# A change to a kernel

A Trainium2 kernel in raw Bass. Each change is traced through the code before it is run; then its result is given, and at the end why.

## The kernel

This version passes the check below. Parts that the changes do not touch are left out, as marked.

~~~python
import concourse.bass as bass
from concourse import mybir
from contextlib import ExitStack
F32 = mybir.dt.float32
F16 = mybir.dt.float16
BF16 = mybir.dt.bfloat16
I32 = mybir.dt.int32
ALU = mybir.AluOpType
ACT = mybir.ActivationFunctionType
AX = mybir.AxisListType
B, T, D = 4, 1024, 512
P = 128
NC = D // P
Q = 32
NJ = P // Q
G4 = 4 * D
NG = 4 * NC
TB = T // P
U = 8
UB = U * B
ROUNDS = T // U
XCOLS = T * B
V = 4
VB = V * B
BETWEEN = 3
SUMS = NC * B
# ... lines 27 to 32 stand in the diff
H_SCALE = 2.0 ** 7
W_TOP = 2.0 ** 13
BIG = 3.0e38
class Sems:
    def __init__(self, nc, ctx, prefix, names):
        self.h = {n: ctx.enter_context(nc.semaphore(prefix + n)) for n in names.split()}
    def __getitem__(self, n):
        return self.h[n]
def in_chip_order():
    at = 0
    for chunk, gate, n in RUNS:
        yield at, slice(gate, gate + n), slice(chunk, chunk + NF)
        at += n * NF
def load_weight(dst, src, sp, sem, chunks=range(NC)):
    v = src.rearrange("(k p) (g m) -> p k g m", p=P, g=4)
    for k in chunks:
        for at, gates, units in in_chip_order():
# ... lines 50 to 59 stand in the diff
        w = [m.scratch[:, 2 * PART * D + i * T:2 * PART * D + (i + 1) * T] for i in range(8)]
        ax, pi, dd = w[0:4], w[4:6], w[6:8]
# ... lines 62 to 65 left out
        block = ctx.enter_context(nc.Block())
        def col(k, n):
            return sm[:, k * n_tiles + n:k * n_tiles + n + 1]
        def xt(n):
# ... lines 70 to 72 left out
        def _(sp):
            for k in range(B * TB // PART):
# ... lines 75 to 79 left out
                if k == 1:
                    with nc.allow_non_contiguous_dma(reason="small vectors, features to partitions"):
                        for c in range(NC):
# ... lines 83 to 89 stand in the diff
            pool.wait_ge(s["id0"], 1)
            nc.gpsimd.affine_select(out=m.ident[:], in_=m.ident[:], compare_op=ALU.not_equal, fill=1.0,
                                    base=0, pattern=[[-1, P]], channel_multiplier=1).then_inc(s["id0"], 1)
            nc.gpsimd.memset(m.eps[:], 1e-8)
            nc.gpsimd.memset(m.xa_all[:, NC * XCOLS:], 0.0).then_inc(s["one"], 1)
# ... lines 95 to 100 left out
                    nc.gpsimd.tensor_tensor(dd[n % 2], mk[:, n % 2, 0:T], mk[:, n % 2, 1:T + 1], ALU.subtract).then_inc(s["hot"], 1)
# ... lines 102 to 104 left out
                    nc.gpsimd.tensor_tensor(xt(n), xt(n), gm[:, n % 2, :], ALU.mult).then_inc(s["upd"], 1)
# ... lines 106 to 152 left out
        def _(dve):
# ... lines 154 to 157 left out
            def reciprocal(n):
                dve.wait_ge(s["absd"], n + 1)
                nc.vector.reciprocal(col(1, n), col(0, n)).then_inc(s["recl"], 1)
                dve.wait_ge(s["recl"], n + 1)
                nc.vector.tensor_scalar(col(2, n), col(1, n), 2.0, None, ALU.mult).then_inc(s["recs"], 1)
# ... lines 163 to 178 left out
                nc.vector.scalar_tensor_tensor(col(6, n), mk[:, n % 2, T:T + 1], BIG, col(5, n), ALU.mult, ALU.add).then_inc(s["gate2"], 1)
# ... lines 180 to 182 left out
                nc.vector.tensor_scalar(gm[:, n % 2, :], ax[n % 4], col(6, n), 1.0, ALU.is_ge, ALU.add).then_inc(s["msk"], 1)
            dve.wait_ge(s["cond"], 16 * NC)
            for i in range(n_tiles + 3):
                b, c = divmod(i, NC)
                if c == 0 and b < B:
                    for n in range(b * TB, (b + 1) * TB, 2):
                        dve.wait_ge(s["tp"], n + 1)
                        dst, src = out_of(n)
# ... lines 191 to 194 left out
                    cumulate(i - 2)
                if 1 <= i <= n_tiles:
# ... lines 197 to 207 stand in the diff
        M = NF * B
        H = sbt("H", [P, V, NC, Q], F16)
        HH = sbt("HH", [P, 2, V, NC * B])
        XC = sbt("XC", [P, NC, VB])
        SXB = sbt("SXB", [P, NC, VB])
        XH = sbt("XH", [P, 2, NC, Q], F16)
# ... lines 214 to 218 left out
        CS = sbt("CS", [P, NC, B])
        one_sig = sbt("one_sig", [P, 1])
        low, one_less, em = sbt("low", [P, 1]), sbt("one_less", [P, 1]), sbt("em", [P, 1])
        amaxk = sbt("amaxk", [P, 2 * NC])
        sums = sbt("sums", [P, SUMS])
        amax, amaxall = sbt("amax", [P, 2]), sbt("amaxall", [P, 2])
        usual_i = sbt("usual_i", [P, 1], I32)
        root, e2, rcp, rcpm, sc, sch, sx, common, inv, half_inv = (
            sbt(n, [P, 1]) for n in ("root", "e2", "rcp", "rcpm", "sc", "sch", "sx", "common", "inv", "half_inv"))
        class Half:
            def __init__(self, name, chunk):
                at = 0 if chunk == 0 else GA
                self.ks = range(chunk, chunk + NF)
                self.chunks = slice(chunk, chunk + NF)
                self.cols = slice(chunk * B, (chunk + NF) * B)
                self.banks = [pst(f"P{name}{i}") for i in range(2)]
                self.at, self.gif, self.o = at, (at, at + 3 * NF), (at + 3 * NF, at + 4 * NF)
                pre, state = pst("PRE" + name), sbt("GB" + name, [P, 6 * M])
                self.pre_gif, self.pre_o = (pre[:, 0:3 * M], None) if chunk == 0 else (pre[:, M:4 * M], None)
                self.pre = pre
                blocks = state[:].rearrange("p (n m) -> p n m", m=M)
# ... lines 240 to 248 stand in the diff
        wx_sb, stage, w16, wx16, junk = weights
        xt = x_all[:, 0:NC * XCOLS].rearrange("p (c n) -> p c n", c=NC)
        xt_ahead = x_all[:, 2 * VB:2 * VB + NC * XCOLS].rearrange("p (c n) -> p c n", c=NC)
        block = ctx.enter_context(nc.Block())
        tile_cols = lambda w, k, j, lo, hi: w[:, k, :].rearrange("p (gc j i) -> p gc j i", j=NJ, i=Q)[:, lo:hi, j, :]
# ... lines 254 to 265 stand in the diff
                v = b.rearrange("(g c j i) -> j g c i", g=4, j=NJ, i=Q)
                for at, gates, units in in_chip_order():
                    for g in range(gates.start, gates.stop):
                        here = (at + (g - gates.start) * NF) * Q
                        sp.dma_start(BF[:, here:here + NF * Q].rearrange("p (c i) -> p c i", c=NF),
                                     v[:, g, units, :]).then_inc(s["bias"], 16)
            sp.wait_ge(s["br0"], 1)
            for part in range(3):
# ... lines 274 to 284 stand in the diff
                by_step = lambda a: a.rearrange("p c (u b) -> p c u b", b=B)
                hi, lo = parts(XH[:, buf])[:, :, :, 0, :], parts(XH[:, buf])[:, :, :, 1, :]
                nc.gpsimd.tensor_tensor(XC[:], x, SXB[:], ALU.mult).then_inc(s["xscaled"], 1)
                nc.gpsimd.tensor_tensor(hi, by_step(x), by_step(SXB[:]), ALU.mult).then_inc(s["xhi"], 1)
                pool.wait_ge(s["xscaled"], n)
                pool.wait_ge(s["xhi"], n)
# ... lines 291 to 296 stand in the diff
            for k in range(NC):
                pool.wait_ge(s["amaxk"], k + 1)
                nc.gpsimd.tensor_scalar(g_cols(stage, k), g_cols(stage, k), 2.0, None, ALU.mult).then_inc(s["dbl"], 1)
            for k in range(NC):
                pool.wait_ge(s["amaxk"], NC + k + 1)
# ... lines 302 to 313 stand in the diff
                    pool.wait_ge(s["xh"], pool.snap(r * 2 + (v + 2)))
                    parts_of_x(xt_ahead[:, :, bass.ds(r * UB + v * VB, VB)], v, pool.snap(r * 2 + (v + 3)))
                    ready = pool.snap(r * U + (v * V + V + 1))
                    pool.wait_ge(s["h_a"], ready)
# ... lines 318 to 323 stand in the diff
            def bias_product(half, buf):
                for j in range(NJ):
                    nc.tensor.matmul(half.banks[buf][Q * j:Q * (j + 1), 0:GA * Q], ONES[:], BR[:, j, half_cols(half)],
                                     start=True, stop=False, skip_group_check=True)
            def x_product(half, buf, k, part):
                for j in range(NJ):
                    last = nc.tensor.matmul(half.banks[buf][Q * j:Q * (j + 1), 0:GA * Q], XH[:, buf, k, :],
                                            wx16[:, k, part, j, half_cols(half)], start=False, stop=False, skip_group_check=True)
                return last
            def h_product(half, buf, u, k, part):
                rows = 2 * B * (u + 1)
                for j in range(NJ):
                    last = nc.tensor.matmul(half.banks[buf][Q * j:Q * j + rows, 0:GA * Q], H[:, u, k, 0:rows],
                                            w16[:, part, k, j, half_cols(half)], start=False,
                                            stop=(k == NC - 1 and part == 1), skip_group_check=True)
                return last
            x_order = [(half, k, part) for half in (first, second) for k in range(NC) for part in range(2)]
# ... lines 341 to 346 stand in the diff
            bias_product(second, 0)
            wh_arrived(pe)
            pe.wait_ge(s["dbl"], NC)
            pe.wait_ge(s["cond"], 1)
            for k in range(NC):
                for half in (first, second):
                    for j in range(NJ):
                        last = nc.tensor.matmul(half.banks[0][Q * j:Q * j + B, 0:GA * Q], CS[:, k, :],
                                                tile_cols(stage, k, j, half.at, half.at + GA),
                                                start=False, stop=False, skip_group_check=True)
                last.then_inc(s["cond"], 1)
            pe.wait_ge(s["hi"], 2 * NC)
            pe.wait_ge(s["lo"], 2 * NC)
            pe.wait_ge(s["xh"], 1)
# ... lines 361 to 367 stand in the diff
                        pe.wait_ge(s["h_a"], now)
                        for k, part in of_first:
# ... lines 370 to 373 left out
                        for k, part in of_second:
                            last = h_product(first, v, u, k, part)
                        last.then_inc(s["gates_a"], 1)
                        for k, part in rest + of_second:
                            last = h_product(second, v, u, k, part)
                        last.then_inc(s["gates_b"], 1)
                        if u == 0:
                            pe.wait_ge(s["xh"], pe.snap(r * 2 + (v + 2)))
                            bias_product(first, 1 - v)
                            bias_product(second, 1 - v)
                        for half, k, part in x_order[4 * u:4 * u + 4]:
# ... lines 385 to 390 stand in the diff
                piece = slice(n * T, (n + 1) * T)
                if n >= 8:
                    act.wait_ge(s["sq"], n - 7)
                nc.scalar.activation(junk[:, n % 8, :], x_all[:, piece], ACT.Square, accum_out=sums[:, n:n + 1]).then_inc(s["sq"], 1)
            act.wait_ge(s["amaxall"], 1)
# ... lines 396 to 399 left out
            for k in range(NC):
                act.wait_ge(s["dbl"], k + 1)
                for j in range(NJ):
                    last = nc.scalar.activation(w16[:, 0, k, j, :].rearrange("p (gc i) -> p gc i", i=Q),
                                                tile_cols(stage, k, j, 0, NG), ACT.Copy, scale=sch[:])
                last.then_inc(s["hi"], 1)
            for k in range(NC):
                act.wait_ge(s["dbl"], NC + k + 1)
                act.wait_ge(s["lo"], k + 1)
                act.wait_ge(s["cond"], k + 2)
                for j in range(NJ):
# ... lines 411 to 419 stand in the diff
                        nc.scalar.activation(first.tanhs, first.pre_gif.rearrange("p (n m) -> p n m", n=3), ACT.Tanh,
                                             scale=half_scale).then_inc(s["g_a"], 1)
                        act.wait_ge(s["pre_b"], now)
                        nc.scalar.activation(first.sig_o[:], first.pre_o, ACT.Sigmoid, scale=scale)
                        act.wait_ge(s["c_a"], now)
                        nc.scalar.activation(first.tanh_c, first.c, ACT.Tanh, scale=0.5).then_inc(s["tc_a"], 1)
                        nc.scalar.activation(second.tanhs, second.pre_gif.rearrange("p (n m) -> p n m", n=3), ACT.Tanh,
                                             scale=half_scale).then_inc(s["g_b"], 1)
                        act.wait_ge(s["preo_b"], now)
# ... lines 429 to 434 stand in the diff
                steps(1.0 / (W_TOP * H_SCALE), 0.5 / (W_TOP * H_SCALE))
            with act.Else():
                steps(inv[:], half_inv[:])
        @block.vector
        def _(dve):
# ... lines 440 to 445 left out
                nc.vector.tensor_reduce(amaxk[:, k:k + 1], stage[:, k, :], AX.X, ALU.max, apply_absolute_value=True).then_inc(s["amaxk"], 1)
            for k in range(NC):
                nc.vector.tensor_reduce(amaxk[:, NC + k:NC + k + 1], wx_sb[:, k, :], AX.X, ALU.max, apply_absolute_value=True).then_inc(s["amaxk"], 1)
            dve.wait_ge(s["amaxk"], 2 * NC)
            nc.vector.tensor_reduce(amax[:, 0:1], amaxk[:], AX.X, ALU.max, apply_absolute_value=True).then_inc(s["amax"], 1)
            dve.wait_ge(s["sq"], SUMS)
            nc.vector.tensor_reduce(amax[:, 1:2], sums[:], AX.X, ALU.max, apply_absolute_value=True).then_inc(s["amax"], 1)
            dve.wait_ge(s["bias"], 16 * 8)
            g_bias = BF[:].rearrange("p (h n) -> p h n", h=2)[:, :, 0:NF * Q]
            nc.vector.tensor_scalar(g_bias, g_bias, 2.0, None, ALU.mult).then_inc(s["biasd"], 1)
            dve.wait_ge(s["amaxall"], 1)
            nc.vector.tensor_scalar(e2[:].bitcast(I32), amaxall[:, 0:1].bitcast(I32), 0x7F800000, None, ALU.bitwise_and).then_inc(s["exponent"], 1)
            dve.wait_ge(s["exponent"], 1)
            nc.vector.tensor_scalar(e2[:], e2[:], 2.0 ** -80, 2.0 ** 80, ALU.max, ALU.min).then_inc(s["exponent"], 1)
            dve.wait_ge(s["exponent"], 2)
            nc.vector.tensor_scalar(low[:], e2[:], USUAL[0], None, ALU.is_ge).then_inc(s["exponent"], 1)
            dve.wait_ge(s["exponent"], 3)
            nc.vector.scalar_tensor_tensor(low[:], e2[:], USUAL[1], low[:], ALU.is_le, ALU.mult).then_inc(s["exponent"], 1)
            nc.vector.tensor_scalar(one_less[:], e2[:], -1.0, 1.0, ALU.mult, ALU.add).then_inc(s["exponent"], 1)
            dve.wait_ge(s["exponent"], 5)
            nc.vector.scalar_tensor_tensor(e2[:], one_less[:], low[:], e2[:], ALU.mult, ALU.add).then_inc(s["exponent"], 1)
            dve.wait_ge(s["root"], 1)
            nc.vector.tensor_scalar(em[:].bitcast(I32), root[:].bitcast(I32), 0x7F800000, None, ALU.bitwise_and).then_inc(s["exponent"], 1)
            dve.wait_ge(s["exponent"], 7)
            nc.vector.tensor_scalar(em[:], em[:], H_SCALE, 2.0 ** 40, ALU.max, ALU.min).then_inc(s["exponent"], 1)
            dve.wait_ge(s["exponent"], 8)
            nc.vector.scalar_tensor_tensor(low[:], em[:], H_SCALE, low[:], ALU.is_le, ALU.mult).then_inc(s["exponent"], 1)
# ... lines 473 to 475 left out
            nc.vector.tensor_copy(usual_i[:], low[:]).then_inc(s["usual"], 1)
            nc.vector.tensor_scalar(sc[:], rcp[:], W_TOP, None, ALU.mult).then_inc(s["prep"], 1)
            nc.vector.tensor_scalar(sx[:], rcpm[:], H_SCALE * H_SCALE, None, ALU.mult).then_inc(s["prep"], 1)
            nc.vector.tensor_scalar(sch[:], rcpm[:], rcp[:], W_TOP * H_SCALE, ALU.mult, ALU.mult).then_inc(s["prep"], 1)
            nc.vector.tensor_scalar(common[:], rcpm[:], rcp[:], W_TOP * H_SCALE * H_SCALE, ALU.mult, ALU.mult).then_inc(s["prep"], 1)
            nc.vector.tensor_scalar(inv[:], em[:], e2[:], 1.0 / (W_TOP * H_SCALE * H_SCALE), ALU.mult, ALU.mult).then_inc(s["prep"], 1)
            nc.vector.tensor_scalar(half_inv[:], em[:], e2[:], 0.5 / (W_TOP * H_SCALE * H_SCALE), ALU.mult, ALU.mult).then_inc(s["prep"], 1)
# ... lines 483 to 486 left out
            nc.vector.tensor_scalar(SXB[:], SXB[:], sx[:], None, ALU.mult).then_inc(s["sxb"], 1)
            dve.wait_ge(s["biasd"], 1)
            nc.vector.tensor_scalar(BF[:], BF[:], common[0:NJ, :], None, ALU.mult).then_inc(s["biasd"], 1)
            dve.wait_ge(s["biasd"], 2)
            nc.vector.tensor_copy(BP[:, 0, :], BF[:]).then_inc(s["biasd"], 1)
            dve.wait_ge(s["biasd"], 3)
            nc.vector.tensor_tensor(BF[:], BF[:], BP[:, 0, :], ALU.subtract).then_inc(s["biasd"], 1)
            dve.wait_ge(s["biasd"], 4)
            nc.vector.tensor_copy(BP[:, 1, :], BF[:]).then_inc(s["biasd"], 1)
            dve.wait_ge(s["biasd"], 5)
            nc.vector.tensor_tensor(BP[:, 2, :], BF[:], BP[:, 1, :], ALU.subtract).then_inc(s["biasd"], 1)
# ... lines 498 to 528 left out
            def high_h(half, u):
                return nc.vector.scalar_tensor_tensor(next_h(half, u)[:, :, 0:B], by_unit(half.sig_o[:]), H_SCALE, by_unit(half.tanh_c),
                                                      ALU.mult, ALU.mult)
            def low_h(half, v, u):
# ... lines 533 to 544 stand in the diff
                        dve.wait_ge(s["tr_a"], now)
                        both_parts(first.pre_gif, u, first.gif).then_inc(s["pre_a"], 1)
                        dve.wait_ge(s["gates_b"], now)
                        transposed(second, v, second.gif).then_inc(s["tr_b"], 1)
# ... lines 549 to 563 left out
                        low_h(first, v, u).then_inc(s["h_a"], 1)
                        dve.wait_ge(s["pr_b"], now)
                        new_c(second).then_inc(s["c_b"], 1)
                        dve.wait_ge(s["tc_b"], now)
                        whole_h(second, v, u)
# ... lines 569 to 613 stand in the diff
        def _(pool):
            nc.gpsimd.memset(pad, 0.0)
            for q in range(NC * B):
                c, b = divmod(q, B)
                pool.wait_ge(s["sum"], q + 1)
# ... lines 619 to 696 stand in the diff
                nc.vector.tensor_tensor_scan(row(lr(c), b), running, ni, 0.0, ALU.mult, ALU.add).then_inc(s["hid"], 1)
                dve.wait_ge(s["hid"], q + 1)
# ... lines 699 to 705 stand in the diff
        tp = [ctx.enter_context(nc.psum_tensor(f"s_tp{i}", [P, 512], F32)) for i in range(8)]
        xo = m.xa_all[:, 0:B * TB * D].rearrange("p (n d) -> p n d", d=D)
        block = ctx.enter_context(nc.Block())
        @block.tensor
        def _(pe):
            for n in range(B * TB):
# ... lines 712 to 714 left out
                for c in range(NC):
                    src = m.xb[:, c, 0:XCOLS].rearrange("p (t b) -> p b t", b=B)[:, b, tb * P:(tb + 1) * P]
                    last = nc.tensor.transpose(tp[n % 8][:, c * P:(c + 1) * P], src, m.ident[:])
# ... lines 718 to 736 left out
class Memory:
    def __init__(self, nc, ctx):
        sbt = lambda n, shape: ctx.enter_context(nc.sbuf_tensor(n, shape, F32))
        self.xa_all = sbt("xa", [P, NC * XCOLS + XTAIL])
        self.xb_all = sbt("xb", [P, NC * XCOLS + XTAIL])
        self.scratch = sbt("scratch", [P, 14 * T])
        self.xa = self.xa_all[:, 0:NC * XCOLS].rearrange("p (c n) -> p c n", c=NC)
        self.xb = self.xb_all[:, 0:NC * XCOLS].rearrange("p (c n) -> p c n", c=NC)
        self.ident = sbt("ident", [P, P])
        self.cond = sbt("cond", [P, NC, B])
        self.bias2 = sbt("bias2", [P, 3, NC])
        self.eps = sbt("eps", [P, 1])
        self.one = sbt("one", [P, 1])
# ... lines 750 to 755 stand in the diff
        parts = self.scratch[:, 0:half].bitcast(F16).rearrange("p (s k j n) -> p s k j n", s=2, k=NC, j=NJ)
        x_parts = fp32[1].rearrange("p k n -> p (k n)").bitcast(F16).rearrange("p (k s j n) -> p k s j n", s=2, k=NC, j=NJ)
        return fp32 + [parts, x_parts, self.scratch[:, 0:8 * T].rearrange("p (n t) -> p n t", n=8)]
# ... lines 759 to 773 stand in the diff
        'L2_cond_b_i', 'L2_cond_W_h', 'L2_cond_b_h', 'L3_cond_Wx', 'L3_cond_Wh', 'L3_cond_b']
# ... lines 775 to 789 left out
~~~

## The check

Each version is built for the chip and then run in the instruction-level simulator with its race detector on. The run must end, and the outputs must be finite and agree with the reference within bounds. A version can fail by a data race, a semaphore race, a deadlock, NaN or inf, wrong values, a read of memory that it has not written, or a refusal by the build. The simulator fills memory that was never written with NaN and refuses most reads of bytes that still belong to an earlier tile. The race detector takes semaphore waits and drains, with what follows from them, as order. Queue order serves between TensorE's matmuls and transposes, except in the row-tile case below; on another engine it does not order a compute instruction's write after an earlier compute instruction's read, whatever the distance. It also counts as data races, when nothing orders them, two engines on one PSUM bank and 32-partition quadrant, reads included; two matmuls from different row tiles of one tiling mode into one bank and quadrant; and two Pool instructions in which different Q7 cores both read or both write the same 16 partitions, the cores being counted from each operand's start partition. A wait on an engine's compute instruction covers its earlier compute instructions. Most reads of SBUF or PSUM bytes last written under another tensor's name are refused, padding included.

## Change 1, to the kernel above

~~~diff
--- before.py
+++ after.py
@@ -27,6 +27,12 @@
 PREP = 6
 XTAIL = 2 * UB
 NF = NC // 2
+AHEAD = V
+AB = P
+LATE = T * B // AB - 1
+RPB = AB // UB
+EARLY = LATE - 2
+GATES_AT = ((0, 2), (0, 3), (1, 0))
 RUNS = ((0, 3, 1), (0, 0, 3), (NF, 3, 1), (NF, 0, 3))
 GA = NG // 2
 USUAL = (2.0 ** -6, 1.0)
@@ -50,10 +56,10 @@
             n = (gates.stop - gates.start) * NF
             sp.dma_start(dst[:, k, at * P:(at + n) * P].rearrange("p (g m) -> p g m", m=NF * P),
                          v[:, k, gates, units.start * P:units.stop * P]).then_inc(sem, 16)
-def load_and_sparsify(nc, m, x, cond, lstm_loads):
+def load_and_sparsify(nc, m, x, cond, lstm_loads, small):
     with ExitStack() as ctx:
         s = Sems(nc, ctx, "a_", "x0 x1 cond weights id0 tp cpv cps one absd recs recl expd thd zs cum le "
-                                "hot gat gate2 msk upd recp")
+                                "hot gat gate2 msk upd recp small")
         tp = [ctx.enter_context(nc.psum_tensor(f"tp{i}", [P, 512], F32)) for i in range(8)]
         PART = 4
         ring = m.scratch[:, 0:2 * PART * D].rearrange("p (n d) -> p n d", d=D)
@@ -83,7 +89,11 @@
                             sp.dma_start(m.cond[:, c, :], cond[:, c * P:(c + 1) * P].rearrange("b p -> p b")).then_inc(s["cond"], 16)
             for dst, src in lstm_loads:
                 load_weight(dst, src, sp, s["weights"])
+            with nc.allow_non_contiguous_dma(reason="small vectors, features to partitions"):
+                for dst, src in small:
+                    sp.dma_start(dst, src).then_inc(s["small"], 16)
             sp.wait_ge(s["weights"], 16 * len(RUNS) * NC * len(lstm_loads))
+            sp.wait_ge(s["small"], 16 * len(small))
         @block.gpsimd
         def _(pool):
             nc.gpsimd.memset(m.ident[:], 0.0).then_inc(s["id0"], 1)
@@ -197,11 +207,11 @@
                     reciprocal_pi(i - 1)
                 if i >= 3:
                     mask(i - 3)
-def lstm(nc, m, tag, x_all, weights, wh, b, wh_there, also_load=()):
+def lstm(nc, m, tag, x_all, weights, wh, b, wh_there, front=None):
     with ExitStack() as ctx:
         s = Sems(nc, ctx, tag, "bias biasd biasp exponent usual sxb xh xscaled xhi xw sq vmax root prep zero br0 ones amaxk amax amaxall cond dbl hi lo next "
                                "gates_a tr_a pre_a g_a pr_a c_a tc_a hi_a h_a "
-                               "gates_b tr_b to_b pre_b preo_b g_b pr_b c_b tc_b hi_b h_b xadd "
+                               "z chunk fic fi1 gsum rec inorm ninfo stored tw cw gates_b tr_b to_b pre_b preo_b g_b pr_b c_b tc_b hi_b h_b xadd "
                                + " ".join(f"wh{k}" for k in range(wh_there, NC)))
         sbt = lambda n, shape, dt=F32: ctx.enter_context(nc.sbuf_tensor(tag + n, shape, dt))
         pst = lambda n: ctx.enter_context(nc.psum_tensor(tag + n, [P, 512], F32))
@@ -240,9 +250,15 @@
                 self.tanhs = state[:].rearrange("p (n two m) -> p n two m", two=2, m=M)[:, :, 0, :]
                 self.i_f, self.g_c, self.c = self.tanhs[:, 1:3, :], blocks[:, 0:2, :], blocks[:, 1, :]
                 self.products = sbt("PR" + name, [P, 2, M])[:]
-                self.tanh_c = pst("TC" + name)[:, 0:M]
+                self.tanh_c = tanhs_c[:, chunk * B:(chunk + NF) * B]
                 self.sig_o = sbt("SIGO" + name, [P, M])
+        tanhs_c = pst("TC")
         first, second = Half("A", 0), Half("B", NF)
+        if front:
+            Z = pst("Z")
+            FIC, GS, NORM = sbt("FIC", [P, 3, AB]), sbt("GS", [P, AB]), sbt("NORM", [P, 2, AB])
+            EPS = sbt("EPS", [P, AB])
+            turned = first.banks[1:] + second.banks[1:] + [first.pre, second.pre, tanhs_c, Z]
         assert first.o[1] == second.gif[0]
         first.pre_o, pre_o_and_gif, o_and_gif = second.pre[:, 0:M], second.pre[:, 0:4 * M], (first.o[0], second.gif[1])
         second.pre_o = first.pre[:, 3 * M:4 * M]
@@ -254,12 +270,25 @@
         by_unit = lambda a: a.rearrange("p (c b) -> p c b", b=B)
         g_cols = lambda w, k: w[:, k, :].rearrange("p (h n) -> p h n", h=2)[:, :, 0:NF * P]
         parts = lambda a: a.rearrange("p c (u s b) -> p c u s b", s=2, b=B)
+        def all_rounds(eng, a_round):
+            if not front:
+                with eng.Fori(0, ROUNDS) as r:
+                    a_round(r)
+                return
+            with eng.Fori(0, AHEAD) as r:
+                a_round(r)
+            with eng.Fori(1, ROUNDS // RPB) as block:
+                with eng.Fori(0, RPB) as c:
+                    a_round(eng.snap(block * RPB + c), c, block)
         def wh_arrived(eng, chunks=range(NC)):
             for k in chunks:
                 if k >= wh_there:
                     eng.wait_ge(s[f"wh{k}"], 16 * len(RUNS))
         @block.sync
         def _(sp):
+            if front:
+                for dst, src in front.loads:
+                    sp.dma_start(dst, src).then_inc(s["next"], 16)
             for k in range(wh_there, NC):
                 load_weight(stage, wh, sp, s[f"wh{k}"], [k])
             with nc.allow_non_contiguous_dma(reason="the bias in the order of the column tiles"):
@@ -274,11 +303,17 @@
                 sp.wait_ge(s["biasd"], 3 + 2 * part - (part == 2))
                 for j in range(NJ):
                     sp.dma_start(BR[part:part + 1, j, :], BP[j:j + 1, part, :]).then_inc(s["biasp"], 16)
-            for dst, src in also_load:
-                sp.dma_start(dst, src).then_inc(s["next"], 16)
             sp.wait_ge(s["biasp"], 16 * 3 * NJ)
-            if also_load:
-                sp.wait_ge(s["next"], 16 * len(also_load))
+            if front:
+                for n in range(AHEAD, ROUNDS):
+                    sp.wait_ge(s["ninfo"], n - AHEAD + 1)
+                    sp.dma_start(front.stored(n % RPB, n // RPB - 1), NORM[:]).then_inc(s["stored"], 16)
+                    if n == ROUNDS - 2:
+                        sp.wait_ge(s["stored"], 16 * (1 + RPB * EARLY))
+                        for c in range(1):
+                            sp.dma_start(front.ratios(c, 0, EARLY), front.stored_ratios(c, 0, EARLY)).then_inc(s["next"], 16)
+                sp.wait_ge(s["stored"], 16 * (1 + ROUNDS - AHEAD))
+                sp.wait_ge(s["next"], 16 * (len(front.loads) + 1))
         @block.gpsimd
         def _(pool):
             def parts_of_x(x, buf, n):
@@ -291,6 +326,8 @@
                 nc.gpsimd.tensor_tensor(lo, by_step(XC[:]), hi, ALU.subtract).then_inc(s["xh"], 1)
             nc.gpsimd.memset(BR[:], 0.0).then_inc(s["br0"], 1)
             nc.gpsimd.memset(ONES[:], 0.0).then_inc(s["ones"], 1)
+            if front:
+                nc.gpsimd.memset(EPS[:], 1e-8).then_inc(s["stored"], 16)
             nc.gpsimd.memset(HH[:], 0.0).then_inc(s["xadd"], 2)
             pool.wait_ge(s["ones"], 1)
             nc.gpsimd.memset(ONES[0:3, :].rearrange("p (u s b) -> p u s b", s=2, b=B)[:, :, 0, :], 1.0).then_inc(s["ones"], 1)
@@ -302,12 +339,16 @@
                 nc.gpsimd.tensor_scalar(g_cols(wx_sb, k), g_cols(wx_sb, k), 2.0, None, ALU.mult).then_inc(s["dbl"], 1)
             pool.wait_ge(s["amax"], 2)
             nc.gpsimd.partition_all_reduce(amaxall[:], amax[:], P, bass.bass_isa.ReduceOp.max).then_inc(s["amaxall"], 1)
+            if front:
+                pool.wait_ge(s["cw"], 3 * NC)
             pool.wait_ge(s["sxb"], 2)
             for n in range(2):
                 if n:
                     pool.wait_ge(s["xh"], n)
                 parts_of_x(xt[:, :, n * VB:(n + 1) * VB], n, n + 1)
-            with pool.Fori(0, ROUNDS) as r:
+            def a_round(r, c=None, block=None):
+                if c is not None:
+                    nc.gpsimd.tensor_copy(front.chunk, front.wt_chunk(c)).then_inc(s["chunk"], 1)
                 for v in range(2):
                     done = pool.snap(r * 2 + (v + 1))
                     pool.wait_ge(s["xw"], done)
@@ -318,6 +359,19 @@
                     pool.wait_ge(s["h_b"], ready)
                     here = xt[:, :, bass.ds(r * UB + v * VB, VB)].rearrange("p c (u b) -> p c u b", b=B)
                     nc.gpsimd.tensor_tensor(here, here, HH[:, v].rearrange("p u (c b) -> p c u b", b=B), ALU.add).then_inc(s["xadd"], 1)
+                    if c is not None and v == 0:
+                        front_n = pool.snap(r - (AHEAD - 1))
+                        pool.wait_ge(s["fic"], front_n)
+                        nc.gpsimd.tensor_tensor(GS[:], FIC[:, 0], FIC[:, 1], ALU.add).then_inc(s["fi1"], 1)
+                        pool.wait_ge(s["fi1"], front_n)
+                        nc.gpsimd.tensor_tensor(GS[:], GS[:], EPS[:], ALU.add).then_inc(s["gsum"], 1)
+                        pool.wait_ge(s["rec"], front_n)
+                        nc.gpsimd.tensor_tensor(FIC[:, 1], FIC[:, 1], GS[:], ALU.mult).then_inc(s["inorm"], 1)
+                        pool.wait_ge(s["stored"], pool.snap(r * 16 - 16 * (AHEAD - 1)))
+                        nc.gpsimd.tensor_tensor(NORM[:, 0], FIC[:, 0], GS[:], ALU.mult)
+                        pool.wait_ge(s["inorm"], front_n)
+                        nc.gpsimd.tensor_tensor(NORM[:, 1], FIC[:, 2], FIC[:, 1], ALU.mult).then_inc(s["ninfo"], 1)
+            all_rounds(pool, a_round)
         @block.tensor
         def _(pe):
             half_cols = lambda half: slice(half.at * Q, (half.at + GA) * Q)
@@ -341,6 +395,18 @@
             of_first = [(k, part) for k in first.ks for part in range(2)]
             of_second = [(k, part) for k in second.ks for part in range(2)]
             in_between, rest = of_first[:BETWEEN], of_first[BETWEEN:]
+            def turn(n):
+                w, k = divmod(n, NC)
+                if n >= len(turned):
+                    pe.wait_ge(s["cw"], n - len(turned) + 1)
+                for h in range(NC):
+                    last = nc.tensor.transpose(turned[n % len(turned)][:, h * P:(h + 1) * P],
+                                               front.natural[:, w * NC + h, k * P:(k + 1) * P], m.ident[:])
+                last.then_inc(s["tw"], 1)
+            if front:
+                pe.wait_ge(s["next"], 16 * len(front.loads))
+                for n in range(len(turned)):
+                    turn(n)
             pe.wait_ge(s["biasp"], 16 * 3 * NJ)
             pe.wait_ge(s["ones"], 2)
             bias_product(first, 0)
@@ -361,7 +427,11 @@
             for half, k, part in x_order:
                 last = x_product(half, 0, k, part)
             last.then_inc(s["xw"], 1)
-            with pe.Fori(0, ROUNDS) as r:
+            if front:
+                for n in range(len(turned), 3 * NC):
+                    turn(n)
+                pe.wait_ge(s["cw"], 3 * NC)
+            def a_round(r, c=None, block=None):
                 for v in range(2):
                     for u in range(V):
                         now = pe.snap(r * U + (v * V + u + 1))
@@ -385,6 +455,17 @@
                             last = x_product(half, 1 - v, k, part)
                         if u == V - 1:
                             last.then_inc(s["xw"], 1)
+                        if c is not None and (v, u) in GATES_AT:
+                            w = GATES_AT.index((v, u))
+                            if w == 0:
+                                pe.wait_ge(s["xadd"], pe.snap(r * 2 + 2))
+                                pe.wait_ge(s["chunk"], pe.snap(r - (AHEAD - 1)))
+                            for k in range(NC):
+                                last = nc.tensor.matmul(Z[:, w * AB:(w + 1) * AB], front.chunk[:, w * NC + k, :],
+                                                        xt[:, k, bass.ds(block * AB - AB, AB)], start=(k == 0), stop=(k == NC - 1))
+                            if w == 2:
+                                last.then_inc(s["z"], 1)
+            all_rounds(pe, a_round)
         @block.scalar
         def _(act):
             for n in range(SUMS):
@@ -411,9 +492,14 @@
                     last = nc.scalar.activation(wx16[:, k, 0, j, :].rearrange("p (gc i) -> p gc i", i=Q),
                                                 tile_cols(wx_sb, k, j, 0, NG), ACT.Copy, scale=sc[:])
                 last.then_inc(s["hi"], 1)
+            if front:
+                for n in range(3 * NC):
+                    w, k = divmod(n, NC)
+                    act.wait_ge(s["tw"], NC * (w + 1))
+                    nc.scalar.activation(front.wt[:, w, k, :], turned[n % len(turned)][:], ACT.Copy).then_inc(s["cw"], 1)
             def steps(scale, half_scale):
                 nc.scalar.activation(one_sig[:], m.eps[:], ACT.Sigmoid)
-                with act.Fori(0, ROUNDS) as r:
+                def a_round(r, c=None, block=None):
                     for u in range(U):
                         now = act.snap(r * U + (u + 1))
                         act.wait_ge(s["pre_a"], now)
@@ -429,6 +515,12 @@
                         nc.scalar.activation(second.sig_o[:], second.pre_o, ACT.Sigmoid, scale=scale)
                         act.wait_ge(s["c_b"], now)
                         nc.scalar.activation(second.tanh_c, second.c, ACT.Tanh, scale=0.5).then_inc(s["tc_b"], 1)
+                        if c is not None and u == V:
+                            act.wait_ge(s["z"], act.snap(r - (AHEAD - 1)))
+                            for w, f in enumerate((ACT.Sigmoid, ACT.Sigmoid, ACT.Identity)):
+                                last = nc.scalar.activation(FIC[:, w], Z[:, w * AB:(w + 1) * AB], f, bias=m.bias2[:, w, bass.ds(c, 1)])
+                            last.then_inc(s["fic"], 1)
+                all_rounds(act, a_round)
             act.wait_ge(s["usual"], 1)
             usual = act.value_load(usual_i[0:1, 0:1], min_val=0, max_val=1)
             with act.If(usual != 0):
@@ -533,12 +625,19 @@
                 nxt = next_h(half, u)
                 return nc.vector.scalar_tensor_tensor(nxt[:, :, B:2 * B], by_unit(HH[:, v, u, half.cols]), H_SCALE, nxt[:, :, 0:B],
                                                       ALU.mult, ALU.subtract)
-            with dve.Fori(0, ROUNDS) as r:
+            def a_round(r, c=None, block=None):
                 for v in range(2):
                     for u in range(V):
                         now = dve.snap(r * U + (v * V + u + 1))
                         if u == 0:
                             dve.wait_ge(s["xadd"], dve.snap(r * 2 + (v + 1)))
+                        if c is not None and v == 1 and u >= 2:
+                            if u == 2:
+                                dve.wait_ge(s["gsum"], dve.snap(r - (AHEAD - 1)))
+                            part = GS[:, (u - 2) * AB // 2:(u - 1) * AB // 2]
+                            last = nc.vector.reciprocal(part, part)
+                            if u == 3:
+                                last.then_inc(s["rec"], 1)
                         dve.wait_ge(s["gates_a"], now)
                         transposed(first, v, first.gif).then_inc(s["tr_a"], 1)
                         transposed(first, v, first.o)
@@ -569,45 +668,54 @@
                         high_h(second, u).then_inc(s["hi_b"], 1)
                         dve.wait_ge(s["hi_b"], now)
                         low_h(second, v, u).then_inc(s["h_b"], 1)
+            all_rounds(dve, a_round)
             dve.wait_ge(s["xadd"], 2 * ROUNDS + 2)
-def gated_scan(nc, m, biases2, pad, weights, wx, wh, ahead):
+class Front:
+    def __init__(self, nc, m, weights, biases):
+        self.m, self.natural, self.wt = m, m.natural_weights(), m.turned_weights()
+        self.chunk = m.xb[:, 1, 0:3 * NC * P].rearrange("p (n h) -> p n h", h=P)
+        self.kept = nc.dram_tensor("kept", (2, NC, P, T * B), F32, kind="Internal").ap()
+        units = lambda v: v.rearrange("(c p) -> p c", p=P)
+        self.loads = [(self.natural[:, w * NC:(w + 1) * NC, :], a.rearrange("(h p) d -> p h d", p=P)) for w, a in enumerate(weights)]
+        self.small = [(m.bias2[:, w, :], units(v)) for w, v in enumerate(biases)]
+    def wt_chunk(self, c):
+        return self.wt.rearrange("p w k h -> p (w k) h")[:, :, bass.ds(c * P, P)]
+    def stored(self, c, block):
+        return self.kept[:, c, :, block * AB:(block + 1) * AB].rearrange("w p n -> p w n")
+    def stored_ratios(self, c, lo, hi):
+        return self.kept[0, c, :, lo * AB:hi * AB]
+    def stored_infos(self, c):
+        return self.kept[1, c, :, 0:LATE * AB]
+    def ratios(self, c, lo, hi):
+        return self.m.xb[:, c, lo * AB:hi * AB]
+def gated_scan(nc, m, front, pad, weights, wx, wh, ahead):
     with ExitStack() as ctx:
-        s = Sems(nc, ctx, "g_", "next tw cw z f i gs rg fn inm ni ln one lc ex0 ex1 sn hid sum out small")
+        s = Sems(nc, ctx, "g_", "next z f cand gs rg fn inm ni tail ln one lc ex0 ex1 sn hid sum out "
+                                + " ".join(f"r{c} n{c}" for c in range(NC)))
         sbt = lambda n, shape, dt=F32: ctx.enter_context(nc.sbuf_tensor("g_" + n, shape, dt))
-        banks = [ctx.enter_context(nc.psum_tensor(f"g_z{i}", [P, 512], F32)) for i in range(8)]
-        TBB = P * B
-        natural = m.natural_weights()
-        wt = m.scratch[:, 0:3 * NC * D].rearrange("p (w k h) -> p w k h", w=3, k=NC)
-        F = sbt("F", [P, 2, TBB])
-        I = sbt("I", [P, 2, TBB])
-        GS = sbt("GS", [P, TBB])
+        banks = [ctx.enter_context(nc.psum_tensor(f"g_z{i}", [P, 512], F32)) for i in range(3)]
+        FIC, GS = sbt("FIC", [P, 3, NC, AB]), sbt("GS", [P, NC, AB])
         LC = sbt("LC", [P, 2, T + 1])
-        ni_buf = [m.scratch[:, 3 * NC * D + i * XCOLS:3 * NC * D + (i + 1) * XCOLS] for i in range(2)]
-        items = [(c, n) for c in range(NC) for n in range(TB)]
+        ni_buf = [m.scratch[:, i * XCOLS:(i + 1) * XCOLS] for i in range(2)]
         block = ctx.enter_context(nc.Block())
         row = lambda a, b: a.rearrange("p (t b) -> p b t", b=B)[:, b, :]
         lr = lambda c: m.xb[:, c, 0:XCOLS]
-        def blocks_and_scans(on_block, on_first, on_second):
-            for c, n in items:
-                if c < NC:
-                    on_block(c, n, c * TB + n)
-                if 0 < c < NC:
-                    (on_second if n % 2 else on_first)(c - 1, n // 2, (c - 1) * B + n // 2)
-            c = NC - 1
-            on_first(c, 0, c * B)
-            for b in range(B):
-                if b + 1 < B:
-                    on_first(c, b + 1, c * B + b + 1)
-                on_second(c, b, c * B + b)
+        last_cols = slice(LATE * AB, (LATE + 1) * AB)
         @block.sync
         def _(sp):
-            with nc.allow_non_contiguous_dma(reason="small vectors, features to partitions"):
-                for dst, src in biases2:
-                    sp.dma_start(dst, src).then_inc(s["small"], 16)
-            sp.wait_ge(s["small"], 16 * len(biases2))
-            sp.wait_ge(s["z"], 3 * NC * TB)
+            for c in range(NC):
+                done = EARLY if c == 0 else 0
+                sp.dma_start(front.ratios(c, done, LATE), front.stored_ratios(c, done, LATE)).then_inc(s[f"r{c}"], 16)
+                if c < 2:
+                    sp.dma_start(ni_buf[c][:, 0:LATE * AB], front.stored_infos(c)).then_inc(s[f"n{c}"], 16)
+            for c in range(2, NC):
+                sp.wait_ge(s["sn"], (c - 1) * B)
+                sp.wait_ge(s["hid"], (c - 1) * B)
+                sp.dma_start(ni_buf[c % 2][:, 0:LATE * AB], front.stored_infos(c)).then_inc(s[f"n{c}"], 16)
+            sp.wait_ge(s["z"], 3)
+            sp.wait_ge(s["out"], NF * B)
+            load_weight(weights[0], wx, sp, s["next"])
             sp.wait_ge(s["out"], (NC - 1) * B)
-            load_weight(weights[0], wx, sp, s["next"])
             load_weight(weights[1], wh, sp, s["next"], range(ahead))
             sp.wait_ge(s["next"], 16 * len(RUNS) * (NC + ahead))
         @block.gpsimd
@@ -619,78 +727,65 @@
                 nc.gpsimd.tensor_tensor(row(lr(c), b), row(lr(c), b), row(m.xa[:, c, 0:XCOLS], b), ALU.add).then_inc(s["out"], 1)
         @block.tensor
         def _(pe):
-            for n in range(3 * NC):
-                w, k = divmod(n, NC)
-                if n >= 8:
-                    pe.wait_ge(s["cw"], n - 7)
-                for h in range(NC):
-                    last = nc.tensor.transpose(banks[n % 8][:, h * P:(h + 1) * P], natural[:, w * NC + h, k * P:(k + 1) * P], m.ident[:])
-                last.then_inc(s["tw"], 1)
-            pe.wait_ge(s["cw"], 3 * NC)
-            for n in range(NC * TB):
-                c, blk = divmod(n, TB)
-                if n >= 2:
-                    pe.wait_ge(s["f"], n - 1)
-                    pe.wait_ge(s["i"], n - 1)
-                    pe.wait_ge(s["ni"], n - 1)
-                for w in range(3):
+            for w in range(3):
+                for c in range(NC):
                     for k in range(NC):
-                        last = nc.tensor.matmul(banks[w * 2 + n % 2][:], wt[:, w, k, c * P:(c + 1) * P],
-                                                m.xa[:, k, blk * TBB:(blk + 1) * TBB], start=(k == 0), stop=(k == NC - 1))
-                    last.then_inc(s["z"], 1)
+                        last = nc.tensor.matmul(banks[w][:, c * AB:(c + 1) * AB], front.wt[:, w, k, c * P:(c + 1) * P],
+                                                m.xa[:, k, last_cols], start=(k == 0), stop=(k == NC - 1))
+                last.then_inc(s["z"], 1)
         @block.scalar
         def _(act):
-            act.wait_ge(s["small"], 16 * len(biases2))
-            def gates(c, blk, n):
-                act.wait_ge(s["z"], 3 * n + 1)
-                if n >= 2:
-                    act.wait_ge(s["ni"], n - 1)
-                nc.scalar.activation(F[:, n % 2], banks[n % 2][:], ACT.Sigmoid, bias=m.bias2[:, 0, c:c + 1]).then_inc(s["f"], 1)
-                act.wait_ge(s["z"], 3 * n + 2)
-                nc.scalar.activation(I[:, n % 2], banks[2 + n % 2][:], ACT.Sigmoid, bias=m.bias2[:, 1, c:c + 1]).then_inc(s["i"], 1)
-                act.wait_ge(s["fn"], n + 1)
-                nc.scalar.activation(lr(c)[:, blk * TBB:(blk + 1) * TBB], F[:, n % 2], ACT.Ln, bias=m.eps[:]).then_inc(s["ln"], 1)
+            for w, f in enumerate((ACT.Sigmoid, ACT.Sigmoid, ACT.Identity)):
+                act.wait_ge(s["z"], w + 1)
+                for c in range(NC):
+                    last = nc.scalar.activation(FIC[:, w, c], banks[w][:, c * AB:(c + 1) * AB], f, bias=m.bias2[:, w, c:c + 1])
+                last.then_inc(s["f" if w < 2 else "cand"], 1)
+            def logarithm(c):
+                if c == 0:
+                    act.wait_ge(s["fn"], 1)
+                act.wait_ge(s[f"r{c}"], 16)
+                nc.scalar.activation(lr(c), lr(c), ACT.Ln, bias=m.eps[:]).then_inc(s["ln"], 1)
             def exponentials(c, b, q):
                 act.wait_ge(s["lc"], q + 1)
                 lc = LC[:, q % 2]
                 nc.scalar.activation(row(lr(c), b), lc[:, 0:T], ACT.Exp, scale=-1.0, bias=lc[:, T:T + 1]).then_inc(s["ex0"], 1)
                 act.wait_ge(s["ex0"], q + 1)
                 nc.scalar.activation(lc[:, 1:T + 1], lc[:, 1:T + 1], ACT.Exp).then_inc(s["ex1"], 1)
-            blocks_and_scans(gates, exponentials, lambda c, b, q: None)
+            logarithm(0)
+            for c in range(NC):
+                if c + 1 < NC:
+                    logarithm(c + 1)
+                for b in range(B):
+                    exponentials(c, b, c * B + b)
         @block.vector
         def _(dve):
             nc.vector.memset(LC[:, :, 0:1], 0.0).then_inc(s["one"], 1)
-            for n in range(3 * NC):
-                w, k = divmod(n, NC)
-                dve.wait_ge(s["tw"], n + 1)
-                nc.vector.tensor_copy(wt[:, w, k, :], banks[n % 8][:]).then_inc(s["cw"], 1)
+            dve.wait_ge(s["f"], 2)
+            nc.vector.scalar_tensor_tensor(GS[:], FIC[:, 0], 1e-8, FIC[:, 1], ALU.add, ALU.add).then_inc(s["gs"], 1)
+            dve.wait_ge(s["gs"], 1)
+            nc.vector.reciprocal(GS[:], GS[:]).then_inc(s["rg"], 1)
+            dve.wait_ge(s["rg"], 1)
+            nc.vector.tensor_tensor(m.xb[:, :, last_cols], FIC[:, 0], GS[:], ALU.mult).then_inc(s["fn"], 1)
+            nc.vector.tensor_tensor(FIC[:, 1], FIC[:, 1], GS[:], ALU.mult).then_inc(s["inm"], 1)
+            dve.wait_ge(s["inm"], 1)
+            dve.wait_ge(s["cand"], 1)
+            nc.vector.tensor_tensor(FIC[:, 2], FIC[:, 2], FIC[:, 1], ALU.mult).then_inc(s["ni"], 1)
             dve.wait_ge(s["one"], 1)
-            dve.wait_ge(s["small"], 16 * len(biases2))
+            dve.wait_ge(s["ni"], 1)
             running = m.one[:].broadcast_to([P, T])
-            def ratios(c, blk, n):
-                f, i = F[:, n % 2], I[:, n % 2]
-                dve.wait_ge(s["f"], n + 1)
-                dve.wait_ge(s["i"], n + 1)
-                nc.vector.scalar_tensor_tensor(GS[:], f, 1e-8, i, ALU.add, ALU.add).then_inc(s["gs"], 1)
-                dve.wait_ge(s["gs"], n + 1)
-                nc.vector.reciprocal(GS[:], GS[:]).then_inc(s["rg"], 1)
-                dve.wait_ge(s["rg"], n + 1)
-                nc.vector.tensor_tensor(f, f, GS[:], ALU.mult).then_inc(s["fn"], 1)
-                nc.vector.tensor_tensor(i, i, GS[:], ALU.mult).then_inc(s["inm"], 1)
-                dve.wait_ge(s["inm"], n + 1)
-                dve.wait_ge(s["z"], 3 * n + 3)
-                if blk == 0 and c >= 2:
-                    dve.wait_ge(s["hid"], (c - 1) * B)
-                nc.vector.scalar_tensor_tensor(ni_buf[c % 2][:, blk * TBB:(blk + 1) * TBB], banks[4 + n % 2][:],
-                                               m.bias2[:, 2, c:c + 1], i, ALU.add, ALU.mult).then_inc(s["ni"], 1)
             def log_scan(c, b, q):
-                dve.wait_ge(s["ln"], (c + 1) * TB)
+                dve.wait_ge(s["ln"], c + 1)
                 if q >= 2:
                     dve.wait_ge(s["sum"], q - 1)
                 nc.vector.tensor_tensor_scan(LC[:, q % 2, 1:T + 1], running, row(lr(c), b), 0.0, ALU.mult, ALU.add).then_inc(s["lc"], 1)
             def hidden_scan(c, b, q):
                 ni = row(ni_buf[c % 2], b)
-                dve.wait_ge(s["ni"], (c + 1) * TB)
+                if b == 0:
+                    if c >= 2:
+                        dve.wait_ge(s["hid"], (c - 1) * B)
+                    nc.vector.tensor_copy(ni_buf[c % 2][:, last_cols], FIC[:, 2, c]).then_inc(s["tail"], 1)
+                    dve.wait_ge(s["tail"], c + 1)
+                    dve.wait_ge(s[f"n{c}"], 16)
                 dve.wait_ge(s["ex0"], q + 1)
                 nc.vector.tensor_tensor(ni, ni, row(lr(c), b), ALU.mult).then_inc(s["sn"], 1)
                 dve.wait_ge(s["sn"], q + 1)
@@ -699,7 +794,12 @@
                 dve.wait_ge(s["ex1"], q + 1)
                 nc.vector.scalar_tensor_tensor(row(lr(c), b), LC[:, q % 2, 1:T + 1], m.cond[:, c, b:b + 1], row(lr(c), b),
                                                ALU.mult, ALU.add).then_inc(s["sum"], 1)
-            blocks_and_scans(ratios, log_scan, hidden_scan)
+            items = [(c, b, c * B + b) for c in range(NC) for b in range(B)]
+            log_scan(*items[0])
+            for q, item in enumerate(items):
+                if q + 1 < len(items):
+                    log_scan(*items[q + 1])
+                hidden_scan(*item)
 def store(nc, m, out):
     with ExitStack() as ctx:
         s = Sems(nc, ctx, "s_", "tp cpv cps out")
@@ -750,6 +850,8 @@
         self.small = sbt("small", [P, 7 * B * NC])
     def natural_weights(self):
         return self.scratch[:, NC * G4:NC * G4 + 3 * NC * D].rearrange("p (n d) -> p n d", d=D)
+    def turned_weights(self):
+        return self.scratch[:, NC * G4:NC * G4 + 3 * NC * D].rearrange("p (w k h) -> p w k h", w=3, k=NC)
     def lstm_weights(self, region):
         half = NC * G4
         fp32 = [region[:, i * half:(i + 1) * half].rearrange("p (k n) -> p k n", k=NC) for i in range(2)]
@@ -759,15 +861,12 @@
 def program(nc, x, cond, wx1, wh1, b1, wf, bf, wi, bi, wh, bh, wx3, wh3, b3, out):
     with ExitStack() as ctx:
         m = Memory(nc, ctx)
-        units = lambda b: b.rearrange("(c p) -> p c", p=P)
         weights1, weights3 = m.lstm_weights(m.xb_all), m.lstm_weights(m.xa_all)
+        front = Front(nc, m, (wf, wi, wh), (bf, bi, bh))
         ahead = ((NC - 1) * XCOLS - NC * G4) // G4
-        natural = m.natural_weights()
-        load_and_sparsify(nc, m, x, cond, [(weights1[0], wx1), (weights1[1], wh1)])
-        lstm(nc, m, "p_", m.xa_all, weights1, wh1, b1, NC,
-             also_load=[(natural[:, w * NC:(w + 1) * NC, :], a.rearrange("(h p) d -> p h d", p=P)) for w, a in enumerate((wf, wi, wh))])
-        gated_scan(nc, m, [(m.bias2[:, w, :], units(b)) for w, b in enumerate((bf, bi, bh))], m.xb_all[:, NC * XCOLS:],
-                   weights3, wx3, wh3, ahead)
+        load_and_sparsify(nc, m, x, cond, [(weights1[0], wx1), (weights1[1], wh1)], front.small)
+        lstm(nc, m, "p_", m.xa_all, weights1, wh1, b1, NC, front)
+        gated_scan(nc, m, front, m.xb_all[:, NC * XCOLS:], weights3, wx3, wh3, ahead)
         lstm(nc, m, "q_", m.xb_all, weights3, wh3, b3, ahead)
         store(nc, m, out)
 _INS = ['x', 'cond_1024', 'L1_cond_Wx', 'L1_cond_Wh', 'L1_cond_b', 'L2_cond_W_f', 'L2_cond_b_f', 'L2_cond_W_i',
~~~

### Trace

1. The diff, hunk by hunk.
 - Constants: AB = 128, LATE = 4096/128 − 1 = 31, RPB = 128/32 = 4, EARLY = 29, AHEAD = 4, and GATES_AT.
 - `load_and_sparsify`: the bias DMAs into `m.bias2` move here, on semaphore `small`.
 - `lstm`, names: `also_load` becomes `front`; new semaphores `z chunk fic fi1 gsum rec inorm ninfo stored tw cw`.
 - `Half`: both `tanh_c` now share one bank, `TC`. Bank `Z`, buffers `FIC GS NORM EPS` and the list `turned` are new.
 - `all_rounds`: rounds 0..3 plain, then blocks 1..31 with c in 0..3.
 - Sync: front loads go first on `next`; `NORM` stores go to DRAM `kept`; one early reload of ratios.
 - Pool: `EPS` memset; a `cw` wait before `parts_of_x`; chunk copies and gate arithmetic in the rounds.
 - PE: `turn(n)`, with the first trips before the bias products and the rest after the first x products; Z matmuls in the rounds.
 - ACT: twelve copies into `front.wt` on `cw`; gate activations at u == 4.
 - DVE: reciprocals of `GS` at v == 1, u = 2 and 3.
 - `Front`, `gated_scan`: only the last column block is computed there; the rest is reloaded from `kept`.
 - `Memory.turned_weights` and `program`: wiring.

2. PSUM count. Each Half has two banks and one `pre`, so six in all; `TC` and `Z` make eight, which is the number of banks. It fits. `gated_scan` takes three.

3. The shared `TC` bank. Can ACT write `second.tanh_c` while DVE reads `first.tanh_c`? ACT first waits `act.wait_ge(s["c_b"], now)`. DVE issues `new_c(second).then_inc(s["c_b"], 1)` after the first half's h, and a wait on it covers DVE's earlier reads. For the next step's `first.tanh_c`, ACT waits `c_a`, which DVE raises after the previous step's `high_h(second, u)`. That closes the bank conflict.

4. Natural against turned weights. Both occupy scratch 8192..14335, w by w: natural w is 2048 columns at w·2048 and so is turned w. ACT waits `act.wait_ge(s["tw"], NC * (w + 1))`, so all four transposes of that w have read before the first copy overwrites. The transposes wait for `next` ≥ 48, the three loads. `junk` and `w16` end at 8192. No overlap remains.

5. Length of `turned`: `first.banks[1:]` gives 1, `second.banks[1:]` gives 1, then `first.pre, second.pre, tanhs_c, Z` give 4. The length is 6, while 3·NC = 12 turns are needed. So PE runs turns 0..5 in the prologue:
`for n in range(len(turned)): turn(n)`
and leaves turns 6..11 for later. None of the first six waits for `cw`, because the guard is `n >= len(turned)`. After them `tw` = 6.

6. ACT's copies with `tw` = 6. n = 0..3 have w = 0 and need `tw` ≥ 4, so they run and `cw` reaches 4. n = 4 has w = 1 and needs `tw` ≥ 8. ACT stops there until PE runs turns 6 and 7.
 Would the turns proceed once PE reached them? turn(6) needs `cw` ≥ 1 and turn(9) needs `cw` ≥ 4, both met. Turns 6 and 7 raise `tw` to 8, so copies 4..7 run; turn(10) needs 5 and turn(11) needs 6. This loop has no cycle of its own. The question is whether PE gets there.

7. PE's path to turn 6. After the cond products come
`pe.wait_ge(s["hi"], 2 * NC)`, `pe.wait_ge(s["lo"], 2 * NC)`, `pe.wait_ge(s["xh"], 1)`,
then the loop over `x_order`, `last.then_inc(s["xw"], 1)`, and only then
`for n in range(len(turned), 3 * NC): turn(n)`.
So turn 6 is behind `xh` ≥ 1.
 The printed hunk places the first x products directly between the wait and the remaining turns, with no earlier turn hidden between them.

8. Who raises `xh`? The printed increment is in Pool's `parts_of_x`: `nc.gpsimd.tensor_tensor(lo, by_step(XC[:]), hi, ALU.subtract).then_inc(s["xh"], 1)`. Its count is one per call: the second prologue call waits `xh` ≥ 1, and round r waits `xh` ≥ 2r + v + 2, so the two prologue calls supply exactly the first two. A hidden extra increment would make these waits count the wrong products.
 Could Pool reach its first call? Its order is `partition_all_reduce`, then
`if front: pool.wait_ge(s["cw"], 3 * NC)`,
then `pool.wait_ge(s["sxb"], 2)`, then `parts_of_x(xt[:, :, n * VB:(n + 1) * VB], n, n + 1)`. For the "p_" call `front` is set, so Pool needs `cw` ≥ 12 before any `xh`.

9. The cycle with numbers. Pool waits `cw` ≥ 12 and sees at most 4. ACT waits `tw` ≥ 8 and sees 6. PE waits `xh` ≥ 1 and sees 0, and it alone raises `tw` in turns 6..11. Pool alone raises `xh`.
 Can `cw` come from elsewhere? It is a new name; the diff's only increment is ACT's copy into `front.wt`. A left-out passing line cannot increment a semaphore that did not exist. Is 12 reachable with the six prologue turns? Copies of w = 1 need all four of its transposes, and two of those are turns 6 and 7. It is not reachable.

10. Does anything fail before this? Up to the hang, PE's transposes write banks other than the `banks[0]` that the bias and cond products use, and the loads feed them through `next`. `EPS` is a 512-byte memset on Pool. Bytes added per partition in `lstm` are 1536 + 512 + 1024 + 512 = 3584. The large buffers are 2·65792 + 57344 = 188928 bytes against the roughly 208 KiB (212992) usable per partition that the Trainium skill's SBUF page gives. Some tensor sizes are left out, so the total cannot be formed. New operands are legal: Pool touches only SBUF, while ACT reads PSUM. Nothing printed fails earlier.

11. The later places, briefly. In a round, PE's first Z product waits `xadd` ≥ 2r + 2, which with the initial 2 means all earlier rounds are added, so block − 1 is complete. Pool's rewrite of `chunk` follows its `fic` wait of the round before, which covers PE's reads through `z`. DVE's step 6 waits `gsum`, which needs nothing later than step 4, so this wait closes no cycle. `stored` begins at 16 from the memset, and the first `NORM` write at r = 4 waits 4·16 − 48 = 16, which agrees. None of these rounds is reached.

12. Weighing. The steady state and the shared bank close by their waits. The prologue does not: Pool waits for all twelve turned copies before making the first x parts, and PE waits for those x parts before making the last six turns. This holds on every schedule and precedes every round. The forecast is a hang in the first LSTM's prologue, with Pool at `cw`, ACT at `tw` and PE at `xh`.

Verdict before the run: it deadlocks (chance of passing: 3 in 100).

### Result

The version deadlocked.

~~~text
DeadlockException: Deadlock detected!
simulate(): machine quiescent with 60 timeline(s) still parked — deadlock:
  core 0 I-1153: parked on SemWait { wait: SyncWait { sync_type: semaphore, id: 168, ant_name: Some("p_cw"), wait_mode: sem_ge_imm, wait_value: Some(12), wait_reg: None }, receive_overhead_ns: 8 }
  core 0 I-1409: parked on SemWait { wait: SyncWait { sync_type: semaphore, id: 130, ant_name: Some("p_xh"), wait_mode: sem_ge_imm, wait_value: Some(1), wait_reg: None }, receive_overhead_ns: 29 }
~~~

## Trying a fix

Step 9 found this cycle. `p_cw` with `wait_value: Some(12)` is its Pool wait, `p_xh` with `Some(1)` its PE wait; ACT's `tw` wait is not shown. This repair lets Pool supply `xh` first, while `front.wt` remains guarded before the rounds copy it.

~~~diff
--- before.py
+++ after.py
@@ -340,6 +340,4 @@
             pool.wait_ge(s["amax"], 2)
             nc.gpsimd.partition_all_reduce(amaxall[:], amax[:], P, bass.bass_isa.ReduceOp.max).then_inc(s["amaxall"], 1)
-            if front:
-                pool.wait_ge(s["cw"], 3 * NC)
             pool.wait_ge(s["sxb"], 2)
             for n in range(2):
@@ -347,4 +345,6 @@
                     pool.wait_ge(s["xh"], n)
                 parts_of_x(xt[:, :, n * VB:(n + 1) * VB], n, n + 1)
+            if front:
+                pool.wait_ge(s["cw"], 3 * NC)
             def a_round(r, c=None, block=None):
                 if c is not None:
~~~

Pool raises `xh` without needing `cw`, so PE finishes the first x products and turns 6 to 11, and ACT reaches `cw` 12. `parts_of_x` uses neither `front.wt` nor the turned banks, and the moved wait still precedes every `chunk` copy. No count or buffer changes. The remaining risk is a fault in the rounds or `gated_scan`, which the hang hid; their printed waits appear to close. Chance of passing: 88 in 100.

The patched version stopped with an error in the simulator.

~~~text
RuntimeError: Attempt to update semaphore #114 q_wh2 but uncleared and last updated by a_zs
~~~

### A second try, on top of the first

The first fault is gone: the `p_cw`/`p_xh` deadlock gave way to a hidden one. The message says that `q_wh2` has #114, last updated by `a_zs` and uncleared. The printed lists name 24 semaphores in `a_`, 57 in `p_`, 27 in `g_`, 59 in `q_`, 4 in `s_`: 171. The first message gave `p_cw` id 168, so `a_` starts at 100 and `a_zs` is 114. `q_wh2` is name 166, `a_zs` name 15, so this id recurs 151 names later. Before the change the lists held 142. The eleven names added for `front`, taken by `q_` too, set this off. Dropping them from `q_` leaves 160. The repair aims at no more than 151, so one-off DVE and ACT events of `g_` share counts, `n2` and `n3` reuse `n0` and `n1`, and `small` joins `weights`.

~~~diff
--- before.py
+++ after.py
@@ -60,5 +60,5 @@
     with ExitStack() as ctx:
         s = Sems(nc, ctx, "a_", "x0 x1 cond weights id0 tp cpv cps one absd recs recl expd thd zs cum le "
-                                "hot gat gate2 msk upd recp small")
+                                "hot gat gate2 msk upd recp")
         tp = [ctx.enter_context(nc.psum_tensor(f"tp{i}", [P, 512], F32)) for i in range(8)]
         PART = 4
@@ -92,7 +92,6 @@
             with nc.allow_non_contiguous_dma(reason="small vectors, features to partitions"):
                 for dst, src in small:
-                    sp.dma_start(dst, src).then_inc(s["small"], 16)
-            sp.wait_ge(s["weights"], 16 * len(RUNS) * NC * len(lstm_loads))
-            sp.wait_ge(s["small"], 16 * len(small))
+                    sp.dma_start(dst, src).then_inc(s["weights"], 16)
+            sp.wait_ge(s["weights"], 16 * (len(RUNS) * NC * len(lstm_loads) + len(small)))
         @block.gpsimd
         def _(pool):
@@ -210,7 +209,8 @@
 def lstm(nc, m, tag, x_all, weights, wh, b, wh_there, front=None):
     with ExitStack() as ctx:
-        s = Sems(nc, ctx, tag, "bias biasd biasp exponent usual sxb xh xscaled xhi xw sq vmax root prep zero br0 ones amaxk amax amaxall cond dbl hi lo next "
+        s = Sems(nc, ctx, tag, "bias biasd biasp exponent usual sxb xh xscaled xhi xw sq vmax root prep zero br0 ones amaxk amax amaxall cond dbl hi lo "
                                "gates_a tr_a pre_a g_a pr_a c_a tc_a hi_a h_a "
-                               "z chunk fic fi1 gsum rec inorm ninfo stored tw cw gates_b tr_b to_b pre_b preo_b g_b pr_b c_b tc_b hi_b h_b xadd "
+                               "gates_b tr_b to_b pre_b preo_b g_b pr_b c_b tc_b hi_b h_b xadd "
+                               + ("next z chunk fic fi1 gsum rec inorm ninfo stored tw cw " if front else "")
                                + " ".join(f"wh{k}" for k in range(wh_there, NC)))
         sbt = lambda n, shape, dt=F32: ctx.enter_context(nc.sbuf_tensor(tag + n, shape, dt))
@@ -691,6 +691,6 @@
 def gated_scan(nc, m, front, pad, weights, wx, wh, ahead):
     with ExitStack() as ctx:
-        s = Sems(nc, ctx, "g_", "next z f cand gs rg fn inm ni tail ln one lc ex0 ex1 sn hid sum out "
-                                + " ".join(f"r{c} n{c}" for c in range(NC)))
+        s = Sems(nc, ctx, "g_", "next z f fn ln lc ex0 ex1 sn hid sum out n0 n1 "
+                                + " ".join(f"r{c}" for c in range(NC)))
         sbt = lambda n, shape, dt=F32: ctx.enter_context(nc.sbuf_tensor("g_" + n, shape, dt))
         banks = [ctx.enter_context(nc.psum_tensor(f"g_z{i}", [P, 512], F32)) for i in range(3)]
@@ -712,5 +712,5 @@
                 sp.wait_ge(s["sn"], (c - 1) * B)
                 sp.wait_ge(s["hid"], (c - 1) * B)
-                sp.dma_start(ni_buf[c % 2][:, 0:LATE * AB], front.stored_infos(c)).then_inc(s[f"n{c}"], 16)
+                sp.dma_start(ni_buf[c % 2][:, 0:LATE * AB], front.stored_infos(c)).then_inc(s[f"n{c % 2}"], 16)
             sp.wait_ge(s["z"], 3)
             sp.wait_ge(s["out"], NF * B)
@@ -740,8 +740,8 @@
                 for c in range(NC):
                     last = nc.scalar.activation(FIC[:, w, c], banks[w][:, c * AB:(c + 1) * AB], f, bias=m.bias2[:, w, c:c + 1])
-                last.then_inc(s["f" if w < 2 else "cand"], 1)
+                last.then_inc(s["f"], 1)
             def logarithm(c):
                 if c == 0:
-                    act.wait_ge(s["fn"], 1)
+                    act.wait_ge(s["fn"], 4)
                 act.wait_ge(s[f"r{c}"], 16)
                 nc.scalar.activation(lr(c), lr(c), ACT.Ln, bias=m.eps[:]).then_inc(s["ln"], 1)
@@ -760,17 +760,16 @@
         @block.vector
         def _(dve):
-            nc.vector.memset(LC[:, :, 0:1], 0.0).then_inc(s["one"], 1)
+            nc.vector.memset(LC[:, :, 0:1], 0.0).then_inc(s["fn"], 1)
             dve.wait_ge(s["f"], 2)
-            nc.vector.scalar_tensor_tensor(GS[:], FIC[:, 0], 1e-8, FIC[:, 1], ALU.add, ALU.add).then_inc(s["gs"], 1)
-            dve.wait_ge(s["gs"], 1)
-            nc.vector.reciprocal(GS[:], GS[:]).then_inc(s["rg"], 1)
-            dve.wait_ge(s["rg"], 1)
+            nc.vector.scalar_tensor_tensor(GS[:], FIC[:, 0], 1e-8, FIC[:, 1], ALU.add, ALU.add).then_inc(s["fn"], 1)
+            dve.wait_ge(s["fn"], 2)
+            nc.vector.reciprocal(GS[:], GS[:]).then_inc(s["fn"], 1)
+            dve.wait_ge(s["fn"], 3)
             nc.vector.tensor_tensor(m.xb[:, :, last_cols], FIC[:, 0], GS[:], ALU.mult).then_inc(s["fn"], 1)
-            nc.vector.tensor_tensor(FIC[:, 1], FIC[:, 1], GS[:], ALU.mult).then_inc(s["inm"], 1)
-            dve.wait_ge(s["inm"], 1)
-            dve.wait_ge(s["cand"], 1)
-            nc.vector.tensor_tensor(FIC[:, 2], FIC[:, 2], FIC[:, 1], ALU.mult).then_inc(s["ni"], 1)
-            dve.wait_ge(s["one"], 1)
-            dve.wait_ge(s["ni"], 1)
+            nc.vector.tensor_tensor(FIC[:, 1], FIC[:, 1], GS[:], ALU.mult).then_inc(s["fn"], 1)
+            dve.wait_ge(s["fn"], 5)
+            dve.wait_ge(s["f"], 3)
+            nc.vector.tensor_tensor(FIC[:, 2], FIC[:, 2], FIC[:, 1], ALU.mult).then_inc(s["fn"], 1)
+            dve.wait_ge(s["fn"], 6)
             running = m.one[:].broadcast_to([P, T])
             def log_scan(c, b, q):
@@ -784,7 +783,7 @@
                     if c >= 2:
                         dve.wait_ge(s["hid"], (c - 1) * B)
-                    nc.vector.tensor_copy(ni_buf[c % 2][:, last_cols], FIC[:, 2, c]).then_inc(s["tail"], 1)
-                    dve.wait_ge(s["tail"], c + 1)
-                    dve.wait_ge(s[f"n{c}"], 16)
+                    nc.vector.tensor_copy(ni_buf[c % 2][:, last_cols], FIC[:, 2, c]).then_inc(s["fn"], 1)
+                    dve.wait_ge(s["fn"], c + 7)
+                    dve.wait_ge(s[f"n{c % 2}"], 16 * (c // 2 + 1))
                 dve.wait_ge(s["ex0"], q + 1)
                 nc.vector.tensor_tensor(ni, ni, row(lr(c), b), ALU.mult).then_inc(s["sn"], 1)
~~~

The lists now hold 23, 57, 18, 47 and 4 names, 149 in all, two below the inferred 151. DVE raises `fn` in program order: 1 to 6, then `c + 7`. The second load on `n0` or `n1` is issued only after `hid`, behind the wait for the first load. Risks are a left-out use of a dropped name or wait on `weights`, a mistaken limit, and a fault in the last LSTM or `store` not yet reached. Chance of passing: 82 in 100.

The patched version passed the check.

The run confirms both repairs together, in the simulator and not on a chip. The patch cures: Pool's `cw` wait still precedes its rounds, and a total of 149 names passes. It does not prove the inferred limit of 151. "The eleven names" are not the whole growth: of the 29 names added, `p_` and `q_` took 22, `g_` six and `a_` one. Given up are separate semaphores, chiefly in `gated_scan`; no part of the change.

## Why change 1 failed

The rule behind the first fault is in the code: an engine runs its waits in program order, so a wait never ends when the increment that it needs lies, through one engine or several, behind a wait for an increment that the waiting engine makes only after its own wait. Before the change no `cw` wait stood ahead of Pool's `parts_of_x`, and PE had no turns to run in `lstm`.

The second fault follows from the simulator's message: a semaphore last updated under another name may not be updated again uncleared. The stages open their semaphores one after another and the printed code clears none, so the names of all five calls count together. Before the change the total was small enough.

A chip would hang too on the first fault: the Trainium skill's page on debugging hangs names unsatisfiable semaphore waits as a cause. Not run on a chip.

The trace in hindsight. The forecast of a hang was right. Steps 7 to 9 decided it and hold.

Step 3 cites the order of `c_a` and of `new_c(second)`, part of which lies in left-out lines, and step 10 could not form the space total. The failing version built and reached simulation, which settles the space doubt. The patched version passed with the shared `TC` bank and the weights turned in place, so the check found no fault in what steps 3 and 4 describe, nor in the rounds of step 11.

The trace listed new names in step 1 but never counted semaphores over all stages. That left the second fault unseen until the hang was gone.

To carry over. When a change adds a wait, or moves work behind an existing one, follow the wait back to the last increment that it counts and through the waits that stand before that increment, and check that none of them needs an increment that lies behind the first wait. When a change adds semaphores, add up the names over all stages of the program, and count a routine once for each call.
